# A change to a kernel

A Trainium2 kernel in raw Bass. Each change is traced through the code before it is run; then its result is given, and at the end why.

## The inputs

From the reference program:

~~~python
kernel_name = 'mk_conv_attn_hybrid_d2_conv_nhwc256_r4_748602'
~~~

The reference program's inputs, by name, type and shape:

~~~text
x: float32 [8, 16, 16, 64]
L0_conv_om_kernel: float32 [3, 3, 64, 27]
L0_conv_om_bias: float32 [27]
L0_conv_kernel: float32 [576, 64]
L0_conv_bias: float32 [1, 1, 1, 64]
L1_attn_ln_gamma: float32 [64]
L1_attn_ln_beta: float32 [64]
L1_attn_f_in_proj_w: float32 [256, 64]
L1_attn_f_conv_w: float32 [128, 1, 4]
L1_attn_f_conv_b: float32 [128]
L1_attn_f_x_proj_w: float32 [48, 128]
L1_attn_f_dt_proj_w: float32 [128, 16]
L1_attn_f_dt_proj_b: float32 [128]
L1_attn_f_A_log: float32 [128, 16]
L1_attn_f_D: float32 [128]
L1_attn_f_out_proj_w: float32 [64, 128]
L1_attn_b_in_proj_w: float32 [256, 64]
L1_attn_b_conv_w: float32 [128, 1, 4]
L1_attn_b_conv_b: float32 [128]
L1_attn_b_x_proj_w: float32 [48, 128]
L1_attn_b_dt_proj_w: float32 [128, 16]
L1_attn_b_dt_proj_b: float32 [128]
L1_attn_b_A_log: float32 [128, 16]
L1_attn_b_D: float32 [128]
L1_attn_b_out_proj_w: float32 [64, 128]
L1_ffn_W_gat: float32 [64, 16]
L1_ffn_att_src: float32 [4, 4]
L1_ffn_att_dst: float32 [4, 4]
L1_ffn_b_gat: float32 [16]
L1_ffn_ln_gamma: float32 [16]
L1_ffn_ln_beta: float32 [16]
L1_ffn_W1: float32 [4, 64, 128]
L1_ffn_b1: float32 [4, 128]
L1_ffn_W2: float32 [4, 128, 64]
L1_ffn_b2: float32 [4, 64]
L1_ffn_edge_index: int32 [2, 262144]
~~~

## The kernel

This version passes the check below. Parts that the changes do not touch are left out, as marked.

~~~python
from contextlib import ExitStack
import concourse.bass as bass
from concourse import mybir
P = 128
BATCH, HEIGHT, WIDTH, C = 8, 16, 16, 64
SEQ = HEIGHT * WIDTH
T = BATCH * SEQ
NT = T // P
K2 = 9
OM = 3 * K2
OMW = 32
DI, DS, DTR, TAPS = 128, 16, 16, 4
SEQP = SEQ + 2 * (TAPS - 1)
HALF = T // 2
# ... lines 15 to 28 left out
CAP = 56
# ... lines 30 to 32 left out
TPQ = NT // OMQ
DVE_TAPS = [5, 4] + [3] * (NT - 2)
NPO = T // P
# ... lines 36 to 42 left out
HEADS, EXP = 4, 4
HE = HEADS * EXP
ROW = HE + HEADS
# ... lines 46 to 57 stand in the diff
F32 = mybir.dt.float32
BF16 = mybir.dt.bfloat16
I32 = mybir.dt.int32
# ... lines 61 to 74 left out
def program(nc, a, out):
    with ExitStack() as ctx:
        def sb(name, shape, dt=F32):
            return ctx.enter_context(nc.sbuf_tensor(name, shape, dt))
        def sem(name):
            return ctx.enter_context(nc.semaphore(name))
        ps = ctx.enter_context(nc.psum_tensor("ps", [P, 8, 512], F32))
        def banks(lo, n, parts=P):
            return ps[0:parts, lo:lo + n, :].rearrange("p b n -> p (b n)")
        class Arena:
            def __init__(self, name, words):
                self.mem, self.words, self.top = sb(name, [P, words]), words, 0
            def __call__(self, n, dt=F32, parts=P):
                lo, words = self.top, n if dt != BF16 else (n + 1) // 2
# ... lines 89 to 92 left out
        ident = sb("ident", [P, P])
# ... lines 94 to 103 left out
        sel = sb("sel", [96, 32], BF16)
# ... lines 105 to 118 left out
        neg_a = [sb(f"neg_a{d}", [P, DS]) for d in range(2)]
        diag_d = [sb(f"diag_d{d}", [P, P]) for d in range(2)]
        o_w = [sb(f"o_w{d}", [P, FOLD]) for d in range(2)]
# ... lines 122 to 148 left out
        slot = sb("slot", [P, CAP])
# ... lines 150 to 176 left out
        fold = hr_words[:, 0:2 * FOLD]
# ... lines 178 to 190 left out
        ar = Arena("arena", 26800)
# ... lines 192 to 198 left out
        ar.top = 0
# ... lines 200 to 206 left out
        ar.top = 0
# ... lines 208 to 210 left out
        ar.top = 0
# ... lines 212 to 216 left out
        assert ar.top <= (HI + LO) * HCH // 2
        ar.top = wy_end
        cw_b = [ar(TAPS * DI).rearrange("p (k c) -> p k c", k=TAPS) for _ in range(2)]
        om_t = s_t[1].rearrange("p n q -> p (n q)")[:, 0:TPQ * P]
        ar.top = 0
        xnt = ar(BATCH * SEQP).rearrange("p (b s) -> p b s", b=BATCH)
        x0_at = ar.top
        xs, zs, dtv, uu = ([ar(T)] for _ in range(4))
        bc3 = [ar(T, BF16) for _ in range(2)]
        wg_t = xs[0][0:HE, 0:2 * C]
        loop_at = ar.top
        da = [ar(HALF) for _ in range(2)]
        hh = [ar(HALF) for _ in range(2)]
        gg = [ar(HALF) for _ in range(2)]
        x1_at = ar.top
        for x in (xs, zs, dtv, uu):
            x.append(ar(T))
        ar.top = loop_at
# ... lines 235 to 240 stand in the diff
        hid = [ar(HID * 8) for _ in range(2)]
        assert ar.top <= x0_at + 2 * T
        ar.top = x0_at + 2 * T
        a_e, b_e = (ar(HEADS * NPO * W).rearrange("p (h j w) -> p h j w", h=HEADS, j=NPO) for _ in range(2))
        eo = ar(NPO // 2 * EXP * C).rearrange("p (j e c) -> p j e c", j=NPO // 2, e=EXP)
        assert ar.top <= x1_at
        diff_t = b_e.rearrange("p h j w -> p (h j w)")[:, 0:T // 2]
        left_p = b_e.rearrange("p h j w -> p (h j w)")[:, 0:EXP * NPO * LW].rearrange("p (x j w) -> p x j w", x=EXP, j=NPO)
        ar.top = x1_at
        left_w = ar(HEADS * NPO * LW).rearrange("p (h j w) -> p h j w", h=HEADS, j=NPO)
        assert ar.top <= x1_at + T
# ... lines 252 to 254 left out
        def chunk_exp(wc):
            return banks(2, 2)[:, 0:HEADS * NPO * wc].rearrange("p (h j w) -> p h j w", h=HEADS, j=NPO)
# ... lines 257 to 260 left out
        ar.top = x1_at + T
        prod = ar(HE * NPO * WC_MAX)
        ar.top = x1_at + 2 * T
# ... lines 264 to 268 left out
        br = Arena("arena2", 10528)
        xpad = br(BATCH * (HEIGHT + 2) * (WIDTH + 2)).rearrange("p (b y x) -> p b y x", b=BATCH, x=WIDTH + 2)
        xc = br(T, parts=C).rearrange("p (b q) -> p b q", b=BATCH)
        wx = br(NT * K2 * WIDTH).rearrange("p (t k x) -> p t k x", t=NT, k=K2)
        xn2 = wx.rearrange("p t k x -> p (t k x)")[:, 0:NT * 2 * C].rearrange("p (t r c) -> p t r c", t=NT, r=2)
        s2_at = br.top
        s_buf.append(br(K2 * SEQ).rearrange("p (k y x) -> p k y x", k=K2, x=WIDTH))
        s_rows = [b.rearrange("p k y x -> p k (y x)") for b in s_buf]
        br.top = 0
        own_end = CAP * P // 2
        br.top = s2_at - 512
        sp_ln.append(br(T))
        sp_c.append(br(T))
        assert br.top <= br.words
        br.top = 0
        cs = [br(HALF) for _ in range(2)]
        bx = br(HALF)
        assert br.top <= own_end
        br.top = 0
        b2_rest = br(EXP * C, parts=64)
        b2_part = br(EXP * C, BF16, parts=96)
        br.top = own_end
# ... lines 291 to 301 stand in the diff
            ompad_ready omt_psum omt_ready om_ready om_read off_ready abs_step wx_ready
            hat_ready s_ready s2_ready st_psum st_ready xk_psum xk_ready conv_out t1_ready
            onehot_ready onehot_used hist_ready hist_out hist_back
            ln_var ln_std res_ready res_out res_back xn_ready xn2_ready xnt_psum xnt_ready taps_ready
# ... lines 306 to 312 stand in the diff
        s = {n: sem(n) for n in names}
        block = ctx.enter_context(nc.Block())
        PRE = ("f_", "b_")
        edge_v = a["edges"].rearrange("r (p e) -> r p e", p=P)
        @block.sync
        def _(sp):
# ... lines 319 to 325 left out
            sp.dma_start(b_om[:], a["om_bias"].to_broadcast([P, OM])).then_inc(s["wconv_in"], 16)
            sp.dma_start(w_cv[:], a["kernel"].rearrange("(k c) n -> c k n", c=C)).then_inc(s["wconv_in"], 16)
            sp.dma_start(b_cv[:], a["bias"].to_broadcast([P, C])).then_inc(s["wconv_in"], 16)
# ... lines 329 to 331 left out
            for d, pre in enumerate(PRE):
                sp.dma_start(cw_b[d], a[pre + "conv_w"].to_broadcast([P, TAPS * DI])
# ... lines 334 to 336 left out
            for d, pre in enumerate(PRE):
                sp.dma_start(vec[d][:], a[pre + "vec"]).then_inc(s["wmamba_in"], 16)
                sp.dma_start(xd_w[d][:], a[pre + "xd_w"]).then_inc(s["wmamba_in"], 16)
                for r in range(3):
                    sp.dma_start(xp_w[d][:, 32 * r:32 * r + 32], a[pre + "xp_w"][:, DTR:DTR + 2 * DS]).then_inc(s["wmamba_in"], 16)
                sp.dma_start(dp_w[d][:], a[pre + "dp_w"]).then_inc(s["wmamba_in"], 16)
                sp.dma_start(neg_a[d][:], a[pre + "a_log"]).then_inc(s["wmamba_in"], 16)
                sp.dma_start(o_w[d][:, 0:C], a[pre + "o_w"]).then_inc(s["wmamba_in"], 16)
# ... lines 345 to 351 left out
            sp.dma_start(b2[:], a["b2"].to_broadcast([96, EXP * C])).then_inc(s["wffn_in"], 16)
            sp.dma_start(att[:].rearrange("p a n -> p (a n)"), a["att"].to_broadcast([P, 2 * HE])).then_inc(s["att_in"], 16)
            sp.dma_start(rows16[:].rearrange("p a n -> p (a n)"), a["rows16"].to_broadcast([P, 3 * HE])).then_inc(s["att_in"], 16)
# ... lines 355 to 361 left out
            sp.wait_ge(s["xn_ready"], NT // TPQ)
            sp.dma_start(resb, res_d.rearrange("(p j) c -> p j c", p=P)).then_inc(s["res_back"], 16)
            sp.wait_ge(s["hist_ready"], 1)
# ... lines 365 to 370 stand in the diff
            sp.dma_start(last[:], tab_d[LAST:T, :].to_broadcast([P, ROW])).then_inc(s["last_in"], 16)
            out_v = out.rearrange("(p j) c -> p j c", p=P)
            sp.wait_ge(s["late_ready"], 1)
            sp.dma_start(out_v[:, NPO // 2:NPO], t2[:, NPO // 2:NPO]).then_inc(s["out_done"], 16)
            sp.wait_ge(s["out2_ready"], 1)
            sp.dma_start(out_v[:, 0:POOL_NODES], t2[:, 0:POOL_NODES]).then_inc(s["out_done"], 16)
            sp.wait_ge(s["out_ready"], 1)
            sp.dma_start(out_v[:, POOL_NODES:NPO // 2], t2[:, POOL_NODES:NPO // 2]).then_inc(s["out_done"], 16)
            sp.wait_ge(s["out_done"], 48)
        @block.gpsimd
        def _(g):
            k = Link(g, s["pool_step"])
            k(g.memset(ident[:], 0.0))
            k(g.affine_select(out=ident[:], in_=ident[:], compare_op=ALU.not_equal, fill=1.0, base=0,
                              pattern=[[-1, P]], channel_multiplier=1))
            g.sem_inc(s["ident_ready"], 1)
# ... lines 387 to 420 left out
            def tap_weights(d):
                for r in range(2):
                    rr, tap = slice(C * r, C * r + C), (r if d == 0 else 1 - r)
                    g.tensor_tensor(w_tap[d][rr], in_w[d][rr, 0:DI].unsqueeze(1).to_broadcast([C, TAPS // 2, DI]), cw_b[d][rr, tap:TAPS:2, :],
# ... lines 425 to 428 left out
            g.tensor_tensor(x_tok[:], x_tok[:], b_cv[:].unsqueeze(1).to_broadcast([P, NT, C]), ALU.add).then_inc(s["xb_ready"], 1)
            for i in range(NT):
# ... lines 431 to 434 left out
                kk, nk = slice(DVE_TAPS[i], K2), K2 - DVE_TAPS[i]
                g.tensor_tensor(s_buf[i % 2][:, kk], wy[:, i, kk].unsqueeze(3).to_broadcast([P, nk, HEIGHT, WIDTH]),
                                wx[:, i, kk].unsqueeze(2).to_broadcast([P, nk, HEIGHT, WIDTH]), ALU.mult).then_inc(s["s2_ready"], 1)
# ... lines 438 to 441 left out
                elif i == 5:
                    tap_weights(1)
                elif i == 7:
                    g.wait_ge(s["wmamba_in"], WMAMBA)
# ... lines 446 to 477 stand in the diff
            with g.If(rounds > 0):
                g.wait_ge(s["tab_out"], 16)
                with g.Fori(0, rounds) as r:
                    with g.Fori(0, 8) as c:
# ... lines 482 to 485 left out
                        g.indirect_dma_start(out=left_row[:, 0:ROW], out_offset=None, in_=tab_d,
                                             in_offset=bass.IndirectOffsetOnAxis(ap=left_idx[:, 0:1], axis=0)).then_inc(s["left_row_in"], 16)
# ... lines 488 to 494 left out
                        g.dma_start(left_all.rearrange("p e r -> p (e r)"), left_d.to_broadcast([P, P * (ROW + 1)])).then_inc(s["left_in"], 16)
# ... lines 496 to 498 left out
            for w in range(W):
                g.indirect_dma_start(out=nb[:, w, :], out_offset=None, in_=tab_d,
                                     in_offset=bass.IndirectOffsetOnAxis(ap=src_idx[:, w:w + 1], axis=0)).then_inc(s[f"nb_in{sum(w >= x for x in W_AT[1:])}"], 16)
# ... lines 502 to 508 left out
            g.tensor_tensor(t2[:, jj], t2[:, jj], eo[:, jj, 1, :], ALU.add).then_inc(s["out2_ready"], 1)
        @block.tensor
        def _(pe):
# ... lines 512 to 572 left out
            def hist_chunk(ch):
                pe.wait_ge(s["onehot_ready"], ch + 1)
                for e in range(0, CHUNKS[ch][1], 4):
                    for q in range(4):
                        m = pe.matmul(ps[32 * q:32 * q + 32, 4, 0:LO], one_hi[:, :, e + q], one_lo[:, :, e + q],
                                      start=(ch == 0 and e == 0), stop=(ch == len(CHUNKS) - 1 and e == CHUNKS[ch][1] - 4),
                                      tile_position=(0, 32 * q))
# ... lines 580 to 590 left out
            for i in range(NT):
# ... lines 592 to 611 left out
                elif i == NT - 1:
                    pe.wait_ge(s["fold_ready"], 5)
                    for d in range(2):
                        pe.matmul(ps[:, 7, 256 + 32 * d:256 + 32 * d + ROW], o_wt[d], fold[0:C, C:FOLD], start=True, stop=True).then_inc(s["fold_psum"], 1)
# ... lines 616 to 630 left out
            pe.wait_ge(s["ell_read"], 1)
            pe.transpose(ps[0:1, 4, 3 * P:4 * P], nleft[:, 0:1], ident[:]).then_inc(s["left_psum"], 1)
# ... lines 633 to 664 left out
            def project_z(d):
                for hf in range(2):
# ... lines 667 to 671 left out
                    for q in (2 * hf, 2 * hf + 1):
                        m = pe.matmul(ps[:, 4 * d + q, :], in_w[d][0:C, DI:2 * DI], xnt[0:C, 2 * q:2 * q + 2, TAPS - 1:TAPS - 1 + SEQ],
                                      start=True, stop=True)
                    m.then_inc(s["z_psum"], 1)
            def project_bc_dt(d):
                for hf in range(2):
# ... lines 678 to 681 left out
                    else:
                        pe.wait_ge(s["rest_t_ready"], 1)
# ... lines 684 to 691 left out
            pe.wait_ge(s["dtw_ready"], 2)
            project_bc_dt(0)
            project_x(1)
# ... lines 695 to 781 stand in the diff
                if jp % 4 == 0:
                    pe.wait_ge(s["v_ready"], 8 + 8 * (jp // 4))
                m = pe.transpose(ps[:, 6 + jp // 4, (jp % 4) * P:(jp % 4) * P + P], v_tok[:, 2 * jp:2 * jp + 2, :].rearrange("p j c -> p (j c)"), ident[:])
                if jp % 4 == 3:
                    m.then_inc(s["vt_psum"], 1)
            def expert_bias(h):
                if h:
                    pe.wait_ge(s["eo_read"], 2)
                for bank in (0, 1, 4, 5):
                    pe.matmul(ps[:, bank, :], sel[:, 0:1].to_broadcast([96, P]), b2_part.unsqueeze(1).to_broadcast([96, 2, EXP * C]),
                              start=True, stop=True)
            def expert_out(n):
# ... lines 794 to 797 left out
                for jl in range(8):
                    o = 256 * (jl % 2) + C * e
                    at = 512 * (jl % 2) + P * (jl // 2)
                    m = pe.matmul(ps[:, 4 * (jl // 4) + (jl % 4) // 2, o:o + C], hid[n % 2][:, at:at + P], w2[:, e, :],
                                  start=False, stop=True, skip_group_check=True)
# ... lines 803 to 818 left out
        def _(act):
# ... lines 820 to 825 left out
            for b in range(BATCH):
                f(xpad[C:P, b, 1:1 + HEIGHT, 0:WIDTH], ps[C:P, b // 2, (b % 2) * SEQ:(b % 2) * SEQ + SEQ].rearrange("p (y x) -> p y x", x=WIDTH),
                  ACT.Identity, scale=gnv[C:P, 1, b:b + 1], bias=gnv[C:P, 2, b:b + 1]).then_inc(s["xhat2_ready"], 1)
            act.wait_ge(s["xhat_ready"], BATCH)
            f(xc.rearrange("p b (y x) -> p b y x", x=WIDTH), xpad[0:C, :, 1:1 + HEIGHT, 1:1 + WIDTH], ACT.Copy).then_inc(s["xc_ready"], 1)
            f(pause[:, 3:4], ident[:, 0:1], ACT.Sigmoid)
            act.wait_ge(s["omt_psum"], 1)
            f(om_t, ps[:, 4, :], ACT.Copy).then_inc(s["omt_ready"], 1)
# ... lines 834 to 843 left out
            def xk_copy(n):
# ... lines 845 to 848 left out
                f(xk[b % 2][:, tau, 288 * hf:288 * hf + 288], ps[:, 7, 0:288], ACT.Copy).then_inc(s["xk_ready"], 1)
# ... lines 850 to 857 left out
            for i in range(NT):
                if i >= 2:
                    act.wait_ge(s["conv_out"], i - 1)
                for q in range(3):
                    n = 3 * i + q
                    act.wait_ge(s["st_psum"], n + 1)
                    f(s_t[i % 2][:, 6 * q:6 * q + 6, :].rearrange("p n q -> p (n q)"), banks(2 * (n % 2), 2)[:, 0:6 * P], ACT.Copy).then_inc(s["st_ready"], 1)
# ... lines 865 to 868 left out
                if i == NT - 2:
                    act.wait_ge(s["fold_psum"], 2)
                    f(wg_t, ps[0:HE, 7, 0:2 * C], ACT.Copy).then_inc(s["fold_ready"], 1)
                    for r in range(2):
                        rr, at = slice(C * r, C * r + C), FOLD * r + C
                        f(fold[rr, at:at + HE], ps[rr, 7, 192:192 + HE], ACT.Copy).then_inc(s["fold_ready"], 1)
# ... lines 875 to 878 left out
                if i == NT - 2:
                    act.wait_ge(s["fold_psum"], 3)
                    for r in range(2):
                        rr, at = slice(C * r, C * r + C), FOLD * r + C + HE
                        f(fold[rr, at:at + HEADS], ps[rr, 7, 192 + HE:192 + ROW], ACT.Copy).then_inc(s["fold_ready"], 1)
                elif i == NT - 1:
                    act.wait_ge(s["fold_psum"], 5)
                    for d in range(2):
                        f(o_w[d][:, C:FOLD], ps[:, 7, 256 + 32 * d:256 + 32 * d + ROW], ACT.Copy).then_inc(s["fold_ready"], 1)
# ... lines 888 to 890 left out
            for part in range(2):
# ... lines 892 to 894 left out
                f(xn2[:, sl, 1, :], x_tok[:, sl], ACT.Copy).then_inc(s["xn2_ready"], 1)
# ... lines 896 to 899 left out
            act.wait_ge(s["da_zero"], 1)
            for part in range(2):
                act.wait_ge(s["xnt_psum"], part + 1)
                bb = slice(0, 6) if part == 0 else slice(6, 8)
                for r in range(2):
                    rr = slice(C * r, C * r + C)
                    f(xnt[rr, bb, TAPS - 1 - r:TAPS - 1 - r + SEQ], ps[rr, 3 * part:3 + part, :].rearrange("p b n -> p (b n)").rearrange("p (b s) -> p b s", s=SEQ),
                      ACT.Identity, scale=gb[rr, 0:1], bias=gb[rr, 1:2]).then_inc(s["xnt_ready"], 1)
            act.wait_ge(s["wmamba_in"], WMAMBA)
            for d in range(2):
                f(neg_a[d][:], neg_a[d][:], ACT.Exp).then_inc(s["nega_ready"], 1)
            for d in range(2):
                act.wait_ge(s["nega_ready"], d + 1)
                f(neg_a[d][:], neg_a[d][:], ACT.Copy, scale=-1.0).then_inc(s["nega_ready"], 1)
            for d in range(2):
                act.wait_ge(s["dtw_psum"], 2)
                f(dt_w[d][:], ps[:, 7, DI * d:DI * d + DI], ACT.Copy).then_inc(s["dtw_ready"], 1)
            cols = [slice(HALF * hf, HALF * hf + HALF) for hf in range(2)]
            def silu_z(d):
                for hf in range(2):
                    act.wait_ge(s["z_psum"], 2 * d + hf + 1)
                    f(zs[d][:, cols[hf]], banks(4 * d + 2 * hf, 2), ACT.Silu).then_inc(s["z_ready"], 1)
            for d in range(2):
                for hf in range(2):
                    act.wait_ge(s["xs_psum"], 2 * d + hf + 1)
                    f(xs[d][:, cols[hf]], banks(4 * d + 2 * hf, 2), ACT.Silu, bias=vec[d][:, 0:1]).then_inc(s["xs_ready"], 1)
                    if d == 0 and hf == 0:
                        act.wait_ge(s["look_read"], 1)
                        act.wait_ge(s["rest_t_psum"], 1)
                        f(res_t.rearrange("p a q -> p (a q)"), banks(4, 2), ACT.Copy).then_inc(s["rest_t_ready"], 1)
                for hf in range(2):
                    act.wait_ge(s["dbc_psum"], 2 * d + hf + 1)
                    f(bc3[d][0:96, cols[hf]], banks(4 - 4 * d + 2 * hf, 2, 96), ACT.Copy).then_inc(s["hi_ready"], 1)
                for hf in range(2):
                    act.wait_ge(s["dt_psum"], 2 * d + hf + 1)
                    if d == 0:
                        f(dtv[d][:, cols[hf]], banks(2 * hf, 2), ACT.Relu, bias=vec[d][:, 1:2]).then_inc(s["sp_relu"], 1)
                    f(uu[d][:, cols[hf]], banks(4 * d + 2 * hf, 2), ACT.Abs, bias=vec[d][:, 1:2]).then_inc(s["sp_abs"], 1)
                act.wait_ge(s["sp_abs"], 2 * d + 2)
                f(uu[d], uu[d], ACT.Exp, scale=-1.0).then_inc(s["sp_exp"], 1)
                act.wait_ge(s["sp_exp"], d + 1)
# ... lines 941 to 973 stand in the diff
            for q in range(2):
                act.wait_ge(s["vt_psum"], q + 1)
                f(vt[:, 512 * q:512 * q + 512], ps[:, 6 + q, :], ACT.Copy).then_inc(s["vt_ready"], 1)
            def hidden(n):
# ... lines 978 to 981 left out
                f(hid[n % 2], banks(6, 2), ACT.Gelu, bias=b1[:, e:e + 1]).then_inc(s["hid_ready"], 1)
                if e == 0 and h:
                    experts_read()
            def experts_read():
                act.wait_ge(s["eo_psum"], EXP)
                for hf in range(2):
                    j0 = 4 * hf
                    f(eo[:, j0:j0 + 4].rearrange("p j e c -> p (j e c)"), banks(4 * hf, 2), ACT.Copy).then_inc(s["eo_read"], 1)
# ... lines 990 to 992 left out
            f(g1[:], g1[:], ACT.Exp).then_inc(s["exp_ready"], 1)
            f(g2[:], g2[:], ACT.Exp).then_inc(s["exp_ready"], 1)
            rounds = act.value_load(nleft_i[0:1, 0:1], min_val=0, max_val=EPP)
            with act.If(rounds > 0):
                with act.Fori(0, rounds) as r:
                    with act.Fori(0, 8 * (P // LW)) as c:
                        n = r * (8 * (P // LW)) + c
                        act.wait_ge(s["left_e"], n + 1)
                        f(g1[:], g1[:], ACT.Exp).then_inc(s["left_exp"], 1)
                        f(left_w, left_w, ACT.Exp).then_inc(s["left_exp"], 1)
            for n in range(EARLY, MIDDLE):
                hidden(n)
            for c in range(WCH):
                act.wait_ge(s["e_in"], c + 2)
                f(g1[:], g1[:], ACT.Exp).then_inc(s["exp_ready"], 1)
                e_w = chunk_weights(W_AT[c + 1] - W_AT[c])
                f(chunk_exp(W_AT[c + 1] - W_AT[c]), e_w, ACT.Exp).then_inc(s["exp_ready"], 1)
# ... lines 1010 to 1014 left out
            f(gate[:], gate[:], ACT.Exp).then_inc(s["ln_std"], 1)
        @block.vector
        def _(v):
            k = Link(v, s["dve_step"])
            def bc(ap, axis, n):
                shape = list(ap.unsqueeze(axis).shape)
# ... lines 1021 to 1027 stand in the diff
            v.memset(pause[:], 0.0)
            for b in range(BATCH):
                if b % 2 == 0:
                    v.wait_ge(s["xt_ready"], b // 2 + 1)
                k.go(v.bn_stats(out=st6[:, b, :], in_=ps[:, b // 2, (b % 2) * SEQ:(b % 2) * SEQ + SEQ]))
# ... lines 1033 to 1074 left out
            def read_om():
                v.wait_ge(s["om_ready"], 1)
                tt(om[:].rearrange("p (q i) n -> p i q n", q=OMQ), ps[:, 5, :].rearrange("p (i q n) -> p i q n", i=TPQ, q=OMQ)[:, :, :, 0:OM],
                   b_om[:].unsqueeze(1).unsqueeze(1).to_broadcast([P, TPQ, OMQ, OM]), ALU.add).then_inc(s["om_read"], 1)
# ... lines 1079 to 1113 left out
            def norm(dst, src, diff, sq, st, n, width, out_sem):
# ... lines 1115 to 1127 left out
            def spread(g, src):
                half = slice(TPQ * (g % 2), TPQ * (g % 2) + TPQ)
# ... lines 1130 to 1206 left out
                v.sem_inc(s["look_read"], 1)
# ... lines 1208 to 1216 left out
            def slot_list():
                v.wait_ge(s["ell_psum"], 1)
                v.tensor_copy(ell[:].rearrange("p h w -> p (h w)"), ps[:, 4, 2 * P:2 * P + 2 * W]).then_inc(s["ell_read"], 1)
                v.wait_ge(s["ell_read"], 1)
# ... lines 1221 to 1300 left out
            for r in range(2):
                rr = slice(C * r, C * r + C)
                k(v.memset(xnt[rr, :, 0:TAPS - 1 - r], 0.0))
                m = v.memset(xnt[rr, :, TAPS - 1 - r + SEQ:SEQP], 0.0)
                if r:
                    m.then_inc(s["da_zero"], 1)
# ... lines 1307 to 1313 left out
            ln_end(3)
            left_rounds()
            def rests(d):
# ... lines 1317 to 1322 stand in the diff
            def softplus_low(d):
                v.wait_ge(s["sp_exp"], d + 1)
                k(ts(sp_c[d], uu[d], 1.0, 1.0, ALU.add, ALU.subtract))
                k(tt(sp_c[d], uu[d], sp_c[d], ALU.subtract))
            def softplus_sum(d):
# ... lines 1328 to 1330 left out
                tt(dtv[d], dtv[d], sp_c[d], ALU.add).then_inc(s["dt_ready"], 1)
# ... lines 1332 to 1334 left out
            v.wait_ge(s["bc_ready"], 1)
            rests(1)
            for hf in range(2):
                cols = slice(HALF * hf, HALF * hf + HALF)
                v.wait_ge(s["sp_abs"], 2 + hf + 1)
                ts(dtv[1][:, cols], banks(4 + 2 * hf, 2), vec[1][:, 1:2], 0.0, ALU.add, ALU.max).then_inc(s["sp_relu"], 1)
            softplus_low(1)
            softplus_sum(1)
            def no_decay(d):
# ... lines 1344 to 1359 stand in the diff
                o, x0, x1 = hh[e], da[e], b
                if d:
                    o, x0, x1 = o[:, ::-1], x0[:, ::-1], x1[:, ::-1]
                v.tensor_tensor_scan(o, x0, x1, 0.0, ALU.mult, ALU.add).then_inc(s["scan_ready"], 1)
            def gated(blk):
                d, c0 = blk // 2, (blk % 2) * HALF
                v.wait_ge(s["g_used"], 16 * blk + 18)
                tt(zs[d][:, c0:c0 + HALF], zs[d][:, c0:c0 + HALF], banks(4, 2), ALU.mult).then_inc(s["yg_ready"], 1)
# ... lines 1368 to 1387 stand in the diff
            k(tt(b2_rest, b2[0:64, :], b2_part[0:64, :], ALU.subtract))
            k(v.tensor_copy(b2_part[0:64, :], b2_rest))
            tt(b2_part[0:32, :], b2_rest[0:32, :], b2_part[0:32, :], ALU.subtract).then_inc(s["b2_ready"], 1)
            def tokens(grp):
                j0, j1, bank = J_BANK[grp]
                return ps[:, bank, 0:FOLD * (j1 - j0)].rearrange("p (j n) -> p j n", n=FOLD)
            for grp, (j0, j1, bank) in enumerate(J_BANK):
                v.wait_ge(s["t2_psum"], grp + 1)
                for j in range(j0, j1):
                    v.bn_stats(out=st16[:, j, :], in_=tokens(grp)[:, j - j0, 0:C]).then_inc(s["stats2"], 1)
                v.wait_ge(s["stats2"], j1)
                for j in range(j0, j1):
# ... lines 1400 to 1404 left out
            for grp, (j0, j1, bank) in enumerate(J_BANK):
                tt(hrow[:, j0:j1, :], tokens(grp)[:, :, C:FOLD], bc(lns[:, 5, j0:j1], 2, ROW), ALU.mult).then_inc(s["h_ready"], 1)
            for grp, (j0, j1, bank) in enumerate(J_BANK):
                for j in range(j0, j1):
                    ts(v_tok[:, j, :], tokens(grp)[:, j - j0, 0:C], mv16[:, j, 0:1], lns[:, 5, j:j + 1], ALU.subtract, ALU.mult).then_inc(s["v_ready"], 1)
            for grp, (j0, j1, bank) in enumerate(J_BANK):
                v.tensor_copy(t2[:, j0:j1, :], tokens(grp)[:, :, 0:C]).then_inc(s["t2_ready"], 1)
# ... lines 1412 to 1449 left out
            def left_edges(n, c, at):
                done = [0]
                def step(ins):
                    done[0] += 1
                    ins.then_inc(s["left_step"], 1)
                    v.wait_ge(s["left_step"], at + done[0])
# ... lines 1456 to 1493 left out
            with v.If(rounds > 0):
                with v.Fori(0, rounds) as r:
# ... lines 1496 to 1502 left out
                    with v.Fori(0, 8) as c:
                        at = r * LEFT_ROUND + c * LEFT_COLUMN + 4
# ... lines 1505 to 1557 left out
            for a in range(2):
                j0 = NPO // 2 + 4 * a
# ... lines 1560 to 1617 left out
~~~

## The check

Each version is built for the chip and then run in the instruction-level simulator with its race detector on. The run must end, and the outputs must be finite and agree with the reference within bounds. A version can fail by a data race, a semaphore race, a deadlock, NaN or inf, wrong values, a read of memory that it has not written, or a refusal by the build. The simulator fills memory that was never written with NaN and refuses most reads of bytes that still belong to an earlier tile. The race detector takes semaphore waits and drains, with what follows from them, as order. Queue order serves between TensorE's matmuls and transposes, except in the row-tile case below; on another engine it does not order a compute instruction's write after an earlier compute instruction's read, whatever the distance. It also counts as data races, when nothing orders them, two engines on one PSUM bank and 32-partition quadrant, reads included; two matmuls from different row tiles of one tiling mode into one bank and quadrant; and two Pool instructions in which different Q7 cores both read or both write the same 16 partitions, the cores being counted from each operand's start partition. A wait on an engine's compute instruction covers its earlier compute instructions. Most reads of SBUF or PSUM bytes last written under another tensor's name are refused, padding included.

## Change 1, to the kernel above

~~~diff
--- before.py
+++ after.py
@@ -46,12 +46,13 @@
 FOLD = C + ROW
 JB = 6
 J_BANK = ((0, 6, 2), (6, 12, 3), (12, 16, 0))
+J_GROUP = [0] * 6 + [1] * 6 + [2] * 4
 WMAMBA = 2 * 8 * 16
 HID = 2 * C
 LW = 32
 BIG = 1.0e30
 GROUP = 4
-SLOTS = GROUP + 1
+STATES = 4 * DS
 XK_STREAM, LN_STREAM, COPY_STREAM, Z_STREAM, STATS_STREAM = (24, 20), 26, 10, 12, 14
 LEFT_COLUMN = 9 + (P // LW) * 33
 LEFT_ROUND = 4 + 8 * LEFT_COLUMN
@@ -235,6 +236,7 @@
         sp_ln = [ar(T)]
         sp_c = [ar(T)]
         r1 = ar(T, parts=64)
+        state_rows = ar.mem[C:C + 2 * DS, ar.top - T:ar.top]
         ar.top = 0
         vt = ar(T // 2)
         v_tok, d_tok = (ar(NT * C).rearrange("p (t c) -> p t c", t=NT) for _ in range(2))
@@ -291,11 +293,14 @@
         resb = br(NPO * C).rearrange("p (j c) -> p j c", j=NPO)
         nb = br(W * ROW).rearrange("p (w r) -> p w r", w=W)
         res_t = nb.rearrange("p w r -> p (w r)")[:, 0:NPO // 2 * P].rearrange("p (a q) -> p a q", q=P)
-        t2 = br(NPO * C).rearrange("p (j c) -> p j c", j=NPO)
+        cs.append(br(NPO * C))
+        t2 = cs[2].rearrange("p (j c) -> p j c", j=NPO)
+        cs.append(sb("cs3", [P, HALF])[:])
         nb_t = br(ROW * WC_MAX)
         res_d = nc.dram_tensor("res_scratch", [T, C], F32).ap()
         tab_d = nc.dram_tensor("node_rows", [T, ROW], F32).ap()
         cnt_d = nc.dram_tensor("hist_scratch", [4, T], F32).ap()
+        row_d = nc.dram_tensor("state_rows", [2, 2 * DS, T], F32).ap()
         left_d = nc.dram_tensor("left_scratch", [1, P * (ROW + 1)], F32).ap()
         names = """x_in xb_ready edge_in wconv_in gb_in wmamba_in cw_in wffn_in att_in pool_step xdup_in ident_ready const_ready dve_step act_step
             xt_ready stats_ready pair_ready var_ready std_ready gn_ready xhat_ready xhat2_ready xc_ready
@@ -306,7 +311,7 @@
             xs_psum xs_ready z_psum z_ready dbc_psum hi_ready rest_ready mid_ready bc_ready dt_psum
             dtw_psum dtw_ready sp_relu sp_abs sp_exp sp_ln dt_ready uu_ready nega_ready diag_ready
             own_ready base_psum base_read pay_ready ell_psum idx_ready left_psum left_count left_known
-            ell_read look_read b_psum b_made c_psum bx_ready bx_put da_ready scan_ready c_ready g_ready g_used da_zero yg_ready
+            ell_read look_read rows_kept rows_out c_in0 c_in1 c_in2 c_in3 bx_in b_psum b_made bx_ready bx_put da_ready scan_ready g_ready g_used da_zero yg_ready
             fold_in fold_const fold_psum fold_ready rest_t_psum rest_t_ready b2_ready t2_psum stats2 t2_ready v_ready vt_psum vt_ready h_psum h_ready tab_out last_in nb_in0 nb_in1 nb_in2 nb_in3 e_in exp_ready
             hid_psum hid_ready eo_psum eo_read gate_ready
             left_step pause_step left_idx_ready left_row_in left_out left_in left_e left_exp late_ready out_ready out2_ready out_done""".split()
@@ -365,6 +370,30 @@
             sp.dma_start(cnt_d.rearrange("g (h l) -> (g h) l", l=LO), hist_s[:]).then_inc(s["hist_out"], 16)
             sp.wait_ge(s["hist_out"], 16)
             sp.dma_start(cnt4[:], cnt_d.rearrange("g (p j) -> p g j", p=P)).then_inc(s["hist_back"], 16)
+            def row_of(n, i0):
+                d, c0 = n // (2 * DS), (n // DS) % 2 * HALF
+                return row_d[d, i0:i0 + 1, c0:c0 + HALF].to_broadcast([P, HALF])
+            def b_row(grp):
+                if grp:
+                    sp.wait_ge(s["bx_put"], grp)
+                n = GROUP * grp + GROUP - 1
+                sp.dma_start(bx, row_of(n, n % DS)).then_inc(s["bx_in"], 16)
+            def c_row(n):
+                if n >= GROUP:
+                    sp.wait_ge(s["g_ready"], n - GROUP + 3)
+                sp.dma_start(cs[n % GROUP], row_of(n, DS + n % DS)).then_inc(s[f"c_in{n % GROUP}"], 16)
+            for d in range(2):
+                sp.wait_ge(s["rows_kept"], 2 * d + 2)
+                sp.dma_start(row_d[d], state_rows).then_inc(s["rows_out"], 16)
+                sp.wait_ge(s["rows_out"], 16 * d + 16)
+                if d == 0:
+                    b_row(0)
+                    for n in range(GROUP):
+                        c_row(n)
+            for n in range(GROUP, STATES):
+                c_row(n)
+                if n % GROUP == 0:
+                    b_row(n // GROUP)
             sp.wait_ge(s["h_ready"], 3)
             sp.dma_start(tab_d.rearrange("(p j) r -> p j r", p=P), hrow[:]).then_inc(s["tab_out"], 16)
             sp.wait_ge(s["tab_out"], 16)
@@ -446,32 +475,30 @@
                     for d in range(2):
                         g.tensor_tensor(diag_d[d][:], ident[:], vec[d][:, 2:3].to_broadcast([P, P]), ALU.mult).then_inc(s["diag_ready"], 1)
                         g.wait_ge(s["diag_ready"], d + 1)
+            def own_b(grp):
+                d, c0 = grp // (2 * GROUP), grp // GROUP % 2 * HALF
+                g.wait_ge(s["bx_in"], 16 * grp + 16)
+                g.tensor_tensor(bx, uu[d][:, c0:c0 + HALF], bx, ALU.mult).then_inc(s["bx_ready"], 1)
+            def with_c(n):
+                g.wait_ge(s["scan_ready"], n + 3)
+                g.wait_ge(s[f"c_in{n % GROUP}"], 16 * (n // GROUP) + 16)
+                g.wait_ge(s["g_used"], n + 1)
+                g.tensor_tensor(gg[n % 2], hh[n % 2], cs[n % GROUP], ALU.mult).then_inc(s["g_ready"], 1)
             for d in range(2):
                 g.wait_ge(s["mid_ready"], d + 1)
                 g.tensor_tensor(bc3[d][0:32, :], r1[0:32, :], bc3[d][0:32, :], ALU.subtract).then_inc(s["bc_ready"], 1)
                 g.wait_ge(s["dt_ready"], d + 1)
                 g.tensor_tensor(uu[d], dtv[d], xs[d], ALU.mult).then_inc(s["uu_ready"], 1)
+                if d == 0:
+                    g.wait_ge(s["uu_ready"], 1)
+                    own_b(0)
             g.wait_ge(s["bc_ready"], 2)
             g.wait_ge(s["uu_ready"], 2)
-            def own_b(grp, blk):
-                d, c0 = blk // 2, (blk % 2) * HALF
-                g.wait_ge(s["c_ready"], grp * SLOTS + 2)
-                g.tensor_tensor(bx, uu[d][:, c0:c0 + HALF], bx, ALU.mult).then_inc(s["bx_ready"], 1)
-            def with_c(grp):
-                for r in range(GROUP):
-                    n = grp * GROUP + r
-                    g.wait_ge(s["scan_ready"], n + 3)
-                    g.wait_ge(s["c_ready"], grp * SLOTS + (r + 3))
-                    g.wait_ge(s["g_used"], n + 1)
-                    g.tensor_tensor(gg[r % 2], hh[r % 2], cs[r % 2], ALU.mult).then_inc(s["g_ready"], 1)
-            own_b(0, 0)
-            for blk in range(4):
-                with g.Fori(0, DS // GROUP - 1) as it:
-                    with_c(it + 4 * blk)
-                    own_b(it + (4 * blk + 1), blk)
-                with_c(4 * blk + 3)
-                if blk < 3:
-                    own_b(4 * blk + 4, blk + 1)
+            g.wait_ge(s["rows_out"], 32)
+            for n in range(STATES - 1):
+                with_c(n)
+                if n % GROUP == GROUP - 1:
+                    own_b(n // GROUP + 1)
             g.sem_inc(s["pause_step"], 1)
             g.wait_ge(s["left_known"], 1)
             rounds = g.value_load(nleft_i[0:1, 0:1], min_val=0, max_val=EPP)
@@ -695,87 +722,79 @@
             project_bc_dt(1)
             project_z(0)
             project_z(1)
-            def rows(d, hf, i0, n, e):
+            def rows(n):
+                d, hf = n // (2 * DS), n // DS % 2
                 pe.wait_ge(s["scan_ready"], n + 1)
                 for q in range(2):
-                    m = pe.matmul(ps[:, 6 * e + q, :], sel[:, i0].to_broadcast([96, P]),
+                    m = pe.matmul(ps[:, 6 * (n % 2) + q, :], sel[:, n % DS:n % DS + 1].to_broadcast([96, P]),
                                   bc3[d][0:96, hf * HALF + 512 * q:hf * HALF + 512 * q + 512], start=True, stop=True)
                 m.then_inc(s["b_psum"], 1)
-            def rows_c(d, hf, i0, slot):
-                pe.wait_ge(s["c_ready"], slot + 1)
-                for q in range(2):
-                    m = pe.matmul(ps[:, 2 + q, :], sel[:, i0].to_broadcast([96, P]),
-                                  bc3[d][0:96, hf * HALF + 512 * q:hf * HALF + 512 * q + 512], start=True, stop=True)
-                m.then_inc(s["c_psum"], 1)
-            def add_state(n, e):
+            def add_state(n):
                 pe.wait_ge(s["g_ready"], n + 3)
                 for q in range(2):
-                    m = pe.matmul(ps[:, 4 + q, :], ident[:], gg[e][:, 512 * q:512 * q + 512], start=False, stop=True, skip_group_check=True)
+                    m = pe.matmul(ps[:, 4 + q, :], ident[:], gg[n % 2][:, 512 * q:512 * q + 512], start=False, stop=True, skip_group_check=True)
                 m.then_inc(s["g_used"], 1)
             def skip_path(blk):
                 d, c0 = blk // 2, (blk % 2) * HALF
                 for q in range(2):
                     pe.matmul(ps[:, 4 + q, :], diag_d[d][:], xs[d][:, c0 + 512 * q:c0 + 512 * q + 512], start=True, stop=True)
-            def first_rows(blk):
-                d, hf = blk // 2, blk % 2
-                pe.wait_ge(s["bc_ready"], d + 1)
-                rows_c(d, hf, slice(GROUP - 1, GROUP), 4 * blk * SLOTS)
-                for e in range(2):
-                    rows(d, hf, slice(e, e + 1), 16 * blk + e, e)
-                    if e == 0 and blk == 0:
-                        skip_path(0)
-                    rows_c(d, hf, slice(DS + e, DS + e + 1), 4 * blk * SLOTS + 1 + e)
+            def token_out(j, parts=slice(0, P)):
+                j0, j1, bank = J_BANK[J_GROUP[j]]
+                return ps[parts, bank, FOLD * (j - j0):FOLD * (j - j0) + FOLD]
+            def out_rest(j):
+                j0, j1, bank = J_BANK[J_GROUP[j]]
+                pe.matmul(ps[:, bank, FOLD * (j - j0):FOLD * (j - j0) + 2 * FOLD], res_t[:, j // 2, :], fold, start=(j == j0), stop=True,
+                          skip_group_check=True)
+            def out_forward(j):
+                pe.matmul(token_out(j), zs[0][:, j:T:NPO], o_w[0][:], start=False, stop=True, skip_group_check=True)
+            def out_backward(j, half):
+                at = slice(C * half, C * half + C)
+                return pe.matmul(token_out(j, at), zs[1][:, HALF * half + j:HALF * half + HALF:NPO], o_w[1][:], start=False, stop=True,
+                                 tile_position=(0, C * half), skip_group_check=True)
+            early = J_BANK[2][0]
+            pe.wait_ge(s["bc_ready"], 1)
+            pe.wait_ge(s["z_ready"], 1)
+            rows(0)
             pe.wait_ge(s["z_ready"], 3)
             stream(Z_STREAM, 4)
             pe.wait_ge(s["z_ready"], 4)
             pe.wait_ge(s["rest_ready"], 4)
             pe.wait_ge(s["diag_ready"], 2)
-            first_rows(0)
-            for blk in range(4):
-                d, hf = blk // 2, blk % 2
-                rows(d, hf, slice(2, 3), 16 * blk + 2, 0)
-                rows_c(d, hf, slice(DS + 2, DS + 3), 4 * blk * SLOTS + 3)
-                rows_c(d, hf, slice(DS + 3, DS + 4), 4 * blk * SLOTS + 4)
-                if blk:
+            pe.wait_ge(s["rest_t_ready"], 1)
+            for n in range(STATES):
+                blk, i = n // DS, n % DS
+                if n == 2 * DS:
+                    pe.wait_ge(s["bc_ready"], 2)
+                if n and n % GROUP < GROUP - 1:
+                    rows(n)
+                if n == 1:
+                    skip_path(0)
+                elif i == 3 and blk:
                     pe.wait_ge(s["yg_ready"], blk)
                     skip_path(blk)
-                for e in range(2):
-                    add_state(16 * blk + e, e)
-                with pe.Fori(0, DS // GROUP - 1) as it:
-                    n, slot = it * GROUP + 16 * blk, it * SLOTS + (4 * blk + 1) * SLOTS
-                    rows_c(d, hf, bass.ds(it * GROUP + 7, 1), slot)
-                    for r in range(GROUP):
-                        if r < GROUP - 1:
-                            rows(d, hf, bass.ds(it * GROUP + (4 + r), 1), n + (4 + r), r % 2)
-                        rows_c(d, hf, bass.ds(it * GROUP + (DS + 4 + r), 1), slot + (1 + r))
-                        add_state(n + (2 + r), r % 2)
-                if blk < 3:
-                    first_rows(blk + 1)
-                    for e in range(2):
-                        add_state(16 * blk + DS - 2 + e, e)
-            def token_out(grp, j):
-                j0, j1, bank = J_BANK[grp]
-                return ps[:, bank, FOLD * (j - j0):FOLD * (j - j0) + FOLD]
-            def out_first(grp):
-                j0, j1, bank = J_BANK[grp]
-                for j in range(j0, j1, 2):
-                    pe.matmul(ps[:, bank, FOLD * (j - j0):FOLD * (j - j0) + 2 * FOLD], res_t[:, j // 2, :], fold, start=(j == j0), stop=True,
-                              skip_group_check=True)
-                for j in range(j0, j1):
-                    pe.matmul(token_out(grp, j), zs[0][:, j:T:NPO], o_w[0][:], start=False, stop=True, skip_group_check=True)
-            pe.wait_ge(s["rest_t_ready"], 1)
-            pe.wait_ge(s["yg_ready"], 2)
-            pe.wait_ge(s["c_ready"], 4 * DS // GROUP * SLOTS + 1)
-            out_first(0)
-            add_state(4 * DS - 2, 0)
-            out_first(1)
-            add_state(4 * DS - 1, 1)
-            pe.wait_ge(s["scan_ready"], 4 * DS + 1)
-            out_first(2)
+                if n >= 3:
+                    add_state(n - 3)
+                if blk == 2 and i >= 4:
+                    j = i - 4
+                    if j % 2 == 0:
+                        out_rest(j)
+                    out_forward(j)
+                elif blk == 3 and i >= 4:
+                    out_backward(i - 4, 0)
+            add_state(STATES - 3)
+            pe.wait_ge(s["scan_ready"], STATES + 1)
+            for j in range(early, NPO):
+                if j % 2 == 0:
+                    out_rest(j)
+                out_forward(j)
+            add_state(STATES - 2)
+            add_state(STATES - 1)
+            for j in range(early, NPO):
+                out_backward(j, 0)
             pe.wait_ge(s["yg_ready"], 4)
             for grp in range(3):
                 for j in range(J_BANK[grp][0], J_BANK[grp][1]):
-                    m = pe.matmul(token_out(grp, j), zs[1][:, j:T:NPO], o_w[1][:], start=False, stop=True, skip_group_check=True)
+                    m = out_backward(j, 1)
                 m.then_inc(s["t2_psum"], 1)
             stream(STATS_STREAM, 6)
             for jp in range(NPO // 2):
@@ -941,33 +960,19 @@
                 f(sp_ln[d], uu[d], ACT.Ln, bias=1.0).then_inc(s["sp_ln"], 1)
             silu_z(0)
             silu_z(1)
-            def b_copy(grp):
-                act.wait_ge(s["c_psum"], grp * SLOTS + 1)
-                f(bx, banks(2, 2), ACT.Copy).then_inc(s["c_ready"], 1)
-            def states(grp, src, lo, d, column):
-                for r in range(GROUP):
-                    n, e = grp * GROUP + r, r % 2
-                    act.wait_ge(s["scan_ready"], n + 1)
-                    f(da[e].rearrange("p (b s) -> p b s", s=SEQ)[:, :, lo:lo + SEQ - 1], src, ACT.Exp,
-                      scale=neg_a[d][:, column(r)]).then_inc(s["da_ready"], 1)
-                    if r == 0:
-                        b_copy(grp)
-                    if r == GROUP - 1:
-                        act.wait_ge(s["bx_ready"], grp + 1)
-                        f(banks(6, 2), bx, ACT.Copy).then_inc(s["bx_put"], 1)
-                    act.wait_ge(s["c_psum"], grp * SLOTS + (r + 2))
-                    act.wait_ge(s["g_ready"], n + 1)
-                    f(cs[e], banks(2, 2), ACT.Copy).then_inc(s["c_ready"], 1)
             act.wait_ge(s["nega_ready"], 4)
-            for d in range(2):
-                act.wait_ge(s["dt_ready"], d + 1)
-                act.wait_ge(s["da_zero"], 2 + d)
-                lo = 1 - d
-                for hf in range(2):
-                    blk, c0 = 2 * d + hf, hf * HALF
-                    src = dtv[d][:, c0:c0 + HALF].rearrange("p (b s) -> p b s", s=SEQ)[:, :, lo:lo + SEQ - 1]
-                    with act.Fori(0, DS // GROUP) as it:
-                        states(it + 4 * blk, src, lo, d, lambda r: bass.ds(it * GROUP + r, 1))
+            for n in range(STATES):
+                d, c0, lo = n // (2 * DS), n // DS % 2 * HALF, 1 - n // (2 * DS)
+                if n % (2 * DS) == 0:
+                    act.wait_ge(s["dt_ready"], d + 1)
+                    act.wait_ge(s["da_zero"], 2 + d)
+                act.wait_ge(s["scan_ready"], n + 1)
+                f(da[n % 2].rearrange("p (b s) -> p b s", s=SEQ)[:, :, lo:lo + SEQ - 1],
+                  dtv[d][:, c0:c0 + HALF].rearrange("p (b s) -> p b s", s=SEQ)[:, :, lo:lo + SEQ - 1], ACT.Exp,
+                  scale=neg_a[d][:, n % DS:n % DS + 1]).then_inc(s["da_ready"], 1)
+                if n % GROUP == GROUP - 1:
+                    act.wait_ge(s["bx_ready"], n // GROUP + 1)
+                    f(banks(6, 2), bx, ACT.Copy).then_inc(s["bx_put"], 1)
             f(pause[:, 3:4], ident[:, 0:1], ACT.Sqrt)
             act.wait_ge(s["ln_var"], 9)
             f(lns[:, 4, :], lns[:, 3, :], ACT.Sqrt).then_inc(s["ln_std"], 1)
@@ -1021,7 +1026,6 @@
                 shape[axis] = n
                 return ap.unsqueeze(axis).to_broadcast(shape)
             tt, ts, stt = v.tensor_tensor, v.tensor_scalar, v.scalar_tensor_tensor
-            v.sem_inc(s["c_ready"], 1)
             v.sem_inc(s["g_ready"], 2)
             v.sem_inc(s["g_used"], 2)
             v.sem_inc(s["scan_ready"], 2)
@@ -1317,6 +1321,9 @@
                 for hf in range(2):
                     cols = slice(HALF * hf, HALF * hf + HALF)
                     v.wait_ge(s["hi_ready"], 2 * d + hf + 1)
+                    if d and hf == 0:
+                        v.wait_ge(s["rows_out"], 16)
+                    v.tensor_copy(state_rows[:, cols], ps[C:C + 2 * DS, 4 - 4 * d + 2 * hf:6 - 4 * d + 2 * hf, :].rearrange("p b n -> p (b n)")).then_inc(s["rows_kept"], 1)
                     tt(r1[:, cols], banks(4 - 4 * d + 2 * hf, 2, 64), bc3[d][0:64, cols], ALU.subtract).then_inc(s["rest_ready"], 1)
                 v.wait_ge(s["rest_ready"], 2 * d + 2)
                 v.tensor_copy(bc3[d][0:64, :], r1).then_inc(s["mid_ready"], 1)
@@ -1344,16 +1351,16 @@
                 first = 0 if d == 0 else SEQ - 1
                 k(v.memset(da[0].rearrange("p (b s) -> p b s", s=SEQ)[:, :, first:first + 1], 0.0))
                 v.memset(da[1].rearrange("p (b s) -> p b s", s=SEQ)[:, :, first:first + 1], 0.0).then_inc(s["da_zero"], 1)
-            def scan_state(blk, grp, r):
-                d, c0, n, e = blk // 2, (blk % 2) * HALF, grp * GROUP + r, r % 2
+            def scan_state(n):
+                d, c0, grp, e = n // (2 * DS), n // DS % 2 * HALF, n // GROUP, n % 2
                 b = banks(6 * e, 2)
-                if r < GROUP - 1:
-                    made = grp * (GROUP - 1) + (r + 1)
+                if n % GROUP < GROUP - 1:
+                    made = grp * (GROUP - 1) + n % GROUP + 1
                     v.wait_ge(s["b_psum"], made)
                     tt(b, uu[d][:, c0:c0 + HALF], b, ALU.mult).then_inc(s["b_made"], 1)
                 v.wait_ge(s["da_ready"], n + 1)
                 v.wait_ge(s["g_ready"], n + 1)
-                if r < GROUP - 1:
+                if n % GROUP < GROUP - 1:
                     v.wait_ge(s["b_made"], made)
                 else:
                     v.wait_ge(s["bx_put"], grp + 1)
@@ -1368,20 +1375,18 @@
             v.wait_ge(s["dt_ready"], 2)
             v.wait_ge(s["uu_ready"], 1)
             no_decay(0)
-            for blk in range(4):
-                if blk == 2:
+            for n in range(STATES):
+                if n == 2 * DS:
                     v.wait_ge(s["uu_ready"], 2)
-                    v.wait_ge(s["scan_ready"], 34)
+                    v.wait_ge(s["scan_ready"], n + 2)
                     no_decay(1)
-                for r in range(2):
-                    scan_state(blk, 4 * blk, r)
-                if blk:
-                    gated(blk - 1)
-                for r in range(2, GROUP):
-                    scan_state(blk, 4 * blk, r)
-                with v.Fori(0, DS // GROUP - 1) as it:
-                    for r in range(GROUP):
-                        scan_state(blk, it + (4 * blk + 1), r)
+                scan_state(n)
+                if n % DS == 1 and n > DS:
+                    gated(n // DS - 1)
+            v.wait_ge(s["scan_ready"], STATES + 2)
+            v.wait_ge(s["c_in3"], 16 * (STATES // GROUP))
+            v.wait_ge(s["g_used"], STATES)
+            tt(gg[1], hh[1], cs[GROUP - 1], ALU.mult).then_inc(s["g_ready"], 1)
             gated(3)
             v.wait_ge(s["wffn_in"], 96)
             k(v.tensor_copy(b2_part, b2[:]))
~~~

### Trace

1. Hunks in order.
 - Constants: `J_GROUP` is added, `SLOTS` goes, `STATES = 4 * DS` = 64.
 - `state_rows` is a view of partitions 64..95 over `r1`'s words in "arena".
 - `cs` grows to four: `cs[2]` takes the words of `t2` in "arena2", `cs[3]` is a new tensor `cs3`. `row_d` is a new DRAM scratch.
 - Semaphores: `c_psum` and `c_ready` go; `rows_kept rows_out c_in0..c_in3 bx_in` come.
 - SP: DMA store of `state_rows`, broadcast loads into `bx` and `cs`.
 - Pool: `own_b`, `with_c` unrolled, waits on DMA semaphores.
 - PE: C rows removed, `rows`/`add_state` unrolled, output projection interleaved in banks 2, 3 and 0, with `out_backward` split into row halves.
 - ACT: copies of B and C removed.
 - DVE: `c_ready` seed removed, copy into `state_rows`, unrolled scan, last product done on DVE.

2. `state_rows = ar.mem[C:C + 2 * DS, ar.top - T:ar.top]`. `r1 = ar(T, parts=64)` was just taken, so the slice is r1's 2048 words on partitions 64..95, where `r1` is not used. The source is `ps[C:C + 2 * DS, ...]`, partitions 64..95, where the third copy of the `xp_w` projection lands (`range(3)` columns 32r). Start quadrant 2 is the same on both sides; the copy is PSUM to SBUF, fp32, legal. It is on DVE next to the `tt` that already reads those banks, on one engine. Direction 1's copy waits `rows_out` 16, so the store of direction 0 has finished reading. That closes.

3. Does removal of the later PSUM wait expose the banks? Banks 4..7 (d = 0) and 0..3 (d = 1) are read by the copy before the `tt` that increments `rest_ready`. A wait on `rest_ready` covers the earlier copy on the same engine, so holders of that wait are safe.

4. SP loads, first trips. `sp.wait_ge(s["rows_kept"], 2)`, store, `rows_out` 16, then `b_row(0)` loads `bx` with n = 3, column row 3; `c_row(0..3)` load rows 16..19 into `cs[0..3]`. For n < 4 `c_row` has no further wait. So four loads go out as soon as `rests(0)` has copied and the store has landed. Which other buffers live in those words at that time?

5. Placement in arena2, in words. `xpad` is 8·18·18 = 2592, `xc` 2048, `wx` 16·9·16 = 2304, so `s2_at` = 6944. `br.top = s2_at - 512` = 6432; `sp_ln[1]` is 6432..8480 and `sp_c[1]` is 8480..10528, exactly `br.words`, so `assert br.top <= br.words` holds and confirms the count.
 `own_end` = 56·128/2 = 3584. `cs[0]`, `cs[1]`, `bx` are 0..3072, below it and clear of 6432. `resb` is 3584..4608, `nb` is 4608..4608 + 20W, and `cs[2]` is the 1024 words after that.

6. W is in a line left out, but it is bounded: `res_t` is the first `NPO // 2 * P` = 1024 words of `nb`, and ACT fills it from `banks(4, 2)`, 1024 columns. So 20W ≥ 1024, W ≥ 52. Hence `cs[2]` starts at 5648 or later and ends at 6672 or later. It must also lie within 10528. Its end is past 6432, so `cs[2]` shares words with `sp_ln[1]`, or with `sp_c[1]` for a very large W. All 128 partitions are involved. Before the change those words held only `t2`, first written at `t2_psum`, long after the softplus. The sharing now has a new lifetime: are `sp_ln[1]` and `sp_c[1]` finished when `c_row(2)` writes?

7. First use of `sp_ln[1]`: ACT, `f(sp_ln[d], uu[d], ACT.Ln, bias=1.0)` at d = 1, after `sp_exp` 2. First use of `sp_c[1]`: DVE `softplus_low(1)`, after the same Exp. `softplus_low(1)` stands after `rests(1)`, whose `rows_kept` counts are 3 and 4. `c_row(2)` needs only `rows_kept` 2 and `rows_out` 16, which `rests(0)` provides. So no wait puts `c_row(2)` after direction 1's softplus.

8. Does the reverse order exist, the load finishing before the Ln? Its completion is on `c_in2`. The only waiter on `c_in2` is Pool, `g.wait_ge(s[f"c_in{n % GROUP}"], ...)` in `with_c(2)`, and Pool runs that after `uu_ready` 2, which needs `dt_ready` 2, which `softplus_sum(1)` raises with `tt(dtv[d], dtv[d], sp_c[d], ALU.add)`. That wait is later than the Ln, not earlier. DVE's `rows_out` 16 covers the store, not the four loads behind it. Pool's `bx_in` covers only `b_row(0)`, and the DMA page of the Trainium skill says that two DMAs on one queue do not order each other's completion. Nothing orders the load's write to `cs[2]` against ACT's write to `sp_ln[1]` (or DVE's to `sp_c[1]`). This is a write-write race, and if the load lands first, state 2's C row is overwritten by logarithms.

9. Remaining SP trips. n = 4: waits `g_ready` 3, seed 2 plus product 0, so `cs[0]` has been read. n = 63: waits 62, product 59 done; correct. `b_row(1)` waits `bx_put` 1, the ACT copy out of `bx`; correct. SP's order c(4), b(1) waits on product 0 and on `bx_put` 1; neither needs `bx_in` 2, so there is no cycle here. For `c_row(8)` the wait is `g_ready` 7, product 4, which does not need `b_row(2)`. No deadlock.

10. Pool's last state. Pool does n = 0..62, own_b up to group 15 (n = 59). DVE does n = 63 after `scan_ready` 66, `c_in3` 256 = 16·16 and `g_used` 64, meaning add_state(61) has read `gg[1]`. `add_state(63)` waits `g_ready` 66 = 2 + 64. If DVE incremented before Pool's product 62, the count 65 could be met by another; but add_state(62) waits 65 while product 63 needs `g_used` 64 only, that is, 62 adds, not product 62. So `g_ready` 65 can be met by either Pool's 62 or DVE's 63. That is a second, possible fault, of the semaphore kind, late in the run. `scan_ready` 66 does not order Pool's product 62 first.

11. PE output. `out_rest(4..)` writes banks 2 and 3, in use no more by C rows; bank 0 is still a B bank for even n, so group 2 waits `scan_ready` 65, all but the last scan, and state 63 uses banks 6 and 7. `out_backward(j, 0)` after block 2's gate: block 3, i ≥ 4 follows `yg_ready` 3. Both halves contract the full 128 partitions, with column positions 0 and 64, so no different row tiles arise.

12. Weighing. The overlap of `cs[2]` with direction 1's softplus buffers is certain for every W that lets `res_t` hold 1024 words, and no wait orders it. It comes at the start of the scan, ahead of the `g_ready` ambiguity at the end. The forecast is a data race between the SP load of `cs[2]` and ACT's Ln into `sp_ln[1]`.

Verdict before the run: it fails with a data race (chance of passing: 5 in 100).

### Result

The version failed with a data race.

~~~text
RaceCondition: Single-core race (core 0)
WRITE(arena2) without proper synchronization with prior op WRITE(arena2) that updates c_in2 to 16, but this WRITE only waited on c_in2 >= 0. The prior op is SDMA packets on HWDGE queue of SP (qSPDynamicHW) engines 0,1,2,3,4,5,6,7,8,9,10,11,12,13,14,15 (#57 on engine 0).
Prior Instruction I-119 :  SP DMACopy out=[dt.float32@arena2_set+5728:[[10528, 128], [1, 1024]]] in=[dt.float32@state_rows_set+36864:[[0, 128], [1, 1024]]] queue=qSPDynamicHW mode=Copy oob_is_err=True cce_op=AluOpType.bypass single_packet=False ant_dge_precooked=True  update:S[c_in2]+=16
Current Instruction I-3512 : ACT Activation wait:S[sp_exp]>=2 out=[dt.float32@arena2_set+6432:[[10528, 128], [1, 2048]]] in=[dt.float32@arena_set+24624:[[26800, 128], [1, 2048]], 1, 1, 0] func=ActivationFunctionType.Ln  update:S[sp_ln]++1
~~~

## Trying a fix

Steps 6 to 8 found it: I-119 loads cs[2] at 5728 to 6752, and I-3512 writes sp_ln[1] from 6432 with no wait on c_in2. SP must hold c_row(2) until dt_ready 2. Step 10's g_ready ambiguity needs DVE's last product to wait for g_ready 65.

~~~diff
--- before.py
+++ after.py
@@ -380,4 +380,6 @@
                 sp.dma_start(bx, row_of(n, n % DS)).then_inc(s["bx_in"], 16)
             def c_row(n):
+                if n == 2:
+                    sp.wait_ge(s["dt_ready"], 2)
                 if n >= GROUP:
                     sp.wait_ge(s["g_ready"], n - GROUP + 3)
@@ -1386,4 +1388,5 @@
             v.wait_ge(s["scan_ready"], STATES + 2)
             v.wait_ge(s["c_in3"], 16 * (STATES // GROUP))
+            v.wait_ge(s["g_ready"], STATES + 1)
             v.wait_ge(s["g_used"], STATES)
             tt(gg[1], hh[1], cs[GROUP - 1], ALU.mult).then_inc(s["g_ready"], 1)
~~~

dt_ready 2 follows the softplus sum of direction 1, the likely last reader of sp_ln[1]. Of SP's row transfers it needs only the first store, issued before the new wait, so no cycle arises. Pool's product 62 needs scan 62 and the add of state 60, so DVE's wait for 65 ends as well, and count 66 then follows 65. The remaining risk is a further reuse race in left-out lines. Chance of passing: 80 in 100.

The patched version passed the check.

The run confirms that the two waits together satisfy the check; neither was run alone, and the patched version was not run on a chip. The patch cures the fault. That `softplus_sum(1)` reads `sp_ln[1]` before it raises `dt_ready` is a guess at left-out lines. The first wait also holds back `c_row(3)` and direction 1's store. The second ends the overlap of products 62 and 63.

## Why change 1 failed

The rule that decides: a load into words that an engine's compute instructions still use through another tensor must be ordered after that use by semaphore waits or drains, or by what follows from them, as the check states. A wait on the load's own semaphore orders only what stands behind that wait. In the passing kernel those words got `t2` only after `t2_psum`, when softplus was over.

A chip can be harmed too: engines run unsynchronised (the Trainium skill's overview), so a load landing first loses 320 columns of state 2's C row, and one landing after the Ln can spoil `dtv[1]`. Not run.

The trace in hindsight. The forecast was right, and steps 5 to 8 decided it by the real cause. The offset 5728 gives 20W = 1120 and W = 56, so of step 6's two candidates only `sp_ln[1]` is hit: `cs[2]` ends at 6752 and `sp_c[1]` starts at 8480.

Step 6 is false in "held only `t2`": the same words also held part of `wx` (4640..6944), and 320 of them `sp_ln[1]`, earlier in time. Step 11 is false in "`out_rest(4..)`": `j = i - 4` starts at 0, so `out_rest(0)` comes first.

Step 10's second fault recounts: `g_ready` 65 can come from Pool's product 62 or DVE's 63, and in the second case `add_state(62)` may read `gg[0]` too early. No run shows it. The patched version does not have it: DVE's product 63 starts only at `g_ready` 65, which Pool's product 62 then has to supply.

Step 2's PSUM source partitions rest on left-out projection lines.

To carry over. When a load is moved ahead into a buffer that shares arena words with another tensor, compute both word ranges and check that the load is ordered after the other tensor's last use. A wait on the load's own semaphore that comes after that use does not order them.
